# A change to a kernel

A Trainium2 kernel in Tile. Each change is traced through the code before it is run; then its result is given, and at the end why.

## The kernel

This version passes the check below.

~~~python
from contextlib import ExitStack
import concourse.bass as bass
import concourse.tile as tile
from concourse import mybir
from concourse.masks import make_identity
from concourse._compat import with_exitstack
F32 = mybir.dt.float32
AF = mybir.ActivationFunctionType
ALU = mybir.AluOpType
AX = mybir.AxisListType
PSUM = bass.MemoryType.PSUM
H = 20
D = 16
C = 320
E = 512
S = 256
T = 77
NIP = 4
TT = T - NIP
P = 128
KE = E // P
PAD = 32
CP = H * PAD
HALF = 64
CH = (0, 128, 192)
CK = C + HALF
GV = T + D + 1
UNITS = ((0, 0), (0, 1), (1, 0), (1, 1), (2, 0))
NU = 2 * len(UNITS)
LAG = NU + 3
SCALE = D**-0.5
SEM = 0.5
EPS = 1e-12
@with_exitstack
def tile_two_cross_attentions(ctx: ExitStack, tc: tile.TileContext, a: dict, out: bass.AP):
    nc = tc.nc
    x_in, c_in, cip_in = a["x"], a["ctx"], a["ctx_ip"]
    NB = x_in.shape[1] // S
    NP = NB // 2
    S2 = 2 * S
    const = ctx.enter_context(tc.tile_pool(name="const", bufs=1))
    big = ctx.enter_context(tc.tile_pool(name="big", bufs=2))
    sp = ctx.enter_context(tc.tile_pool(name="sp", bufs=2))
    small = ctx.enter_context(tc.tile_pool(name="small", bufs=4))
    psc = ctx.enter_context(tc.tile_pool(name="psc", bufs=2, space=PSUM))
    dram = ctx.enter_context(tc.tile_pool(name="dram", bufs=1, space=bass.MemoryType.DRAM))
    ptr = ctx.enter_context(tc.tile_pool(name="ptr", bufs=2, space=PSUM))
    pms = ctx.enter_context(tc.tile_pool(name="pms", bufs=2, space=PSUM))
    def load_chan(name):
        w = const.tile([P, 3, C], F32, tag=name, name=name)
        nc.vector.memset(w[:HALF, 2, :], 0.0)
        nc.sync.dma_start(w[:, :2, :], a[name][: 2 * P, :].rearrange("(i p) c -> p i c", p=P))
        nc.sync.dma_start(w[HALF:, 2, :], a[name][2 * P :, :])
        return w
    def load_out(name):
        w = const.tile([P, 3, C], F32, tag=name, name=name)
        nc.vector.memset(w[:HALF, 2, :], 0.0)
        for h in range(H):
            r = h % 8 * D + HALF * (h >= 16)
            nc.sync.dma_start(w[r : r + D, h // 8, :], a[name][h * PAD : h * PAD + D, :])
        return w
    def load_ctx_weight(name, into=None):
        w = const.tile([P, KE, C], F32, tag=name, name=name) if into is None else into
        nc.sync.dma_start(w, a[name].rearrange("(k p) c -> p k c", p=P))
        return w
    def load_key_weight(name, into=None):
        w = const.tile([P, KE, CK], F32, tag=name, name=name) if into is None else into
        rows = a[name].rearrange("(k p) c -> p k c", p=P)
        nc.sync.dma_start(w[:, :, :C], rows)
        nc.sync.dma_start(w[:, :, C:], rows[:, :, C - HALF :])
        return w
    def load_bias(name):
        w = const.tile([P, 3], F32, tag=name, name=name)
        for i, c0 in enumerate(CH):
            nc.sync.dma_start(w[:, i : i + 1], a[name][c0 : c0 + P, :])
        return w
    cts, xts = {}, {}
    def load_context(p):
        ct = cts[p] = big.tile([P, KE, 2, T], F32, tag="ct", name=f"ct{p}", bufs=3)
        nc.sync.dma_start(
            ct.rearrange("p k b t -> p k (b t)"),
            c_in[:, 2 * p * T : 2 * (p + 1) * T].rearrange("(k p) t -> p k t", p=P),
        )
    def load_x(p):
        xt = xts[p] = big.tile([P, 3, S2], F32, tag="x", name=f"x{p}", bufs=3)
        for i, c0 in enumerate(CH):
            nc.sync.dma_start(xt[:, i, :], x_in[c0 : c0 + P, p * S2 : (p + 1) * S2])
    wk, wv, wq, wo, bo = [None] * 2, [None] * 2, [None] * 2, [None] * 2, [None] * 2
    wk[0] = load_key_weight("wk0")
    load_context(0)
    load_x(0)
    wq[0], wv[0] = load_chan("wq0"), load_ctx_weight("wv0")
    wkip = big.tile([P, KE, CK], F32, tag="x", name="wkip", bufs=3)
    wvip = big.tile([P, KE, C], F32, tag="x", name="wvip", bufs=3)
    cip = big.tile([P, KE, NIP * NB], F32, tag="q1", name="cip")
    wk[1], wv[1] = load_key_weight("wk1"), load_ctx_weight("wv1")
    load_ctx_weight("wvip1", wvip)
    load_key_weight("wkip1", wkip)
    nc.sync.dma_start(cip, cip_in.rearrange("(k p) t -> p k t", p=P))
    wo[0], bo[0] = load_out("wo0"), load_bias("bo0")
    wq[1] = load_chan("wq1")
    wo[1], bo[1] = load_out("wo1"), load_bias("bo1")
    smask = const.tile([P, 2], F32, tag="smask", name="smask")
    nc.sync.dma_start(smask, a["smask"])
    ident = const.tile([P, P], F32, tag="ident", name="ident")
    make_identity(nc, ident)
    ones = const.tile([P, P], F32, tag="ones", name="ones")
    nc.vector.memset(ones, 1.0)
    def blocks(name, rows, n, width):
        m = const.tile([P, n], F32, tag=name, name=name)
        nc.gpsimd.memset(m, 1.0)
        nc.gpsimd.affine_select(
            out=m[:rows], in_=m[:rows], pattern=[[-width, n]], compare_op=ALU.is_ge,
            fill=0.0, base=0, channel_multiplier=1,
        )
        nc.gpsimd.affine_select(
            out=m[:rows], in_=m[:rows], pattern=[[width, n]], compare_op=ALU.is_ge,
            fill=0.0, base=width - 1, channel_multiplier=-1,
        )
        return m
    head_mask = blocks("head_mask", P, 8, D)
    nc.gpsimd.tensor_add(head_mask[:, :4], head_mask[:, :4], head_mask[:, 4:])
    ip_mask = blocks("ip_mask", H * NIP, H, NIP)
    vpad = [const.tile([T, H // 2, 3, D], F32, tag=f"v{b}", name=f"v{b}") for b in range(2)]
    gv = [const.tile([TT, H, GV], F32, tag=f"gv{b}", name=f"gv{b}") for b in range(2)]
    for b in range(2):
        nc.vector.memset(vpad[b], 0.0)
        nc.vector.memset(gv[b][:, :, GV - 1 :], 1.0)
    vip_rows = dram.tile([NIP * NB, C], F32, tag="vip_rows", name="vip_rows")
    kipT = const.tile([P, 3, NIP * NB], F32, tag="kipT", name="kipT")
    rip = const.tile([P, NIP * NB], F32, tag="rip", name="rip")
    def image_tokens():
        for i in range(3):
            ps = pms.tile([P, 512], F32, tag="ms", name=f"kip_ps{i}")
            for k in range(KE):
                nc.tensor.matmul(
                    ps[:, : NIP * NB], wkip[:, k, i * P : (i + 1) * P], cip[:, k, :],
                    start=(k == 0), stop=(k == KE - 1),
                )
            nc.scalar.copy(kipT[:, i, :], ps[:, : NIP * NB])
        for r0 in range(0, NIP * NB, P):
            n = min(P, NIP * NB - r0)
            ps = pms.tile([P, 512], F32, tag="ms", name=f"vip_ps{r0}")
            for k in range(KE):
                nc.tensor.matmul(
                    ps[:n, :C], cip[:, k, r0 : r0 + n], wvip[:, k, :], start=(k == 0), stop=(k == KE - 1)
                )
            rows = small.tile([P, C], F32, tag="num", name=f"vip_rows{r0}", bufs=2)
            nc.scalar.copy(rows[:n], ps[:n, :C])
            nc.sync.dma_start(vip_rows[r0 : r0 + n, :], rows[:n])
        sq = wkip.rearrange("p k c -> p (k c)")[:, : KE * NIP * NB].rearrange("p (k t) -> p k t", k=KE)
        nc.vector.tensor_mul(sq, cip, cip)
        ps = pms.tile([P, 512], F32, tag="ms", name="ss_ps")
        for k in range(KE):
            nc.tensor.matmul(ps[:, : NIP * NB], ones, sq[:, k, :], start=(k == 0), stop=(k == KE - 1))
        nc.vector.tensor_scalar_max(rip, ps[:, : NIP * NB], EPS * EPS)
        nc.scalar.activation(rip, rip, AF.Sqrt)
        nc.vector.reciprocal(rip, rip)
    kTs, kbds, qs, vips, aTs = {}, {}, {}, {}, {}
    def keys(l, p, i):
        nt = (T, TT)[l]
        if i == 0:
            kTs[l] = big.tile([P, 3, 2, T], F32, tag=f"kT{l}", name=f"kT{l}_{p}", bufs=1)
        kT = kTs[l]
        ps = pms.tile([P, 512], F32, tag="ms", name=f"k_ps{l}_{p}_{i}")
        pv = ps[:, : 2 * nt].rearrange("p (b t) -> p b t", b=2)
        for k in range(KE):
            nc.tensor.matmul(
                pv, wk[l][:, k, i * P : (i + 1) * P], cts[p][:, k, :, :nt], start=(k == 0), stop=(k == KE - 1)
            )
        nc.scalar.copy(kT[:, i, :, :nt], pv)
        if i < 2:
            return
        if l:
            nc.gpsimd.tensor_copy(
                kT[:, :, :, nt:],
                kipT[:, :, 2 * p * NIP : 2 * (p + 1) * NIP].rearrange("p i (b t) -> p i b t", b=2),
            )
    def keys_by_head(l, p, b):
        kbd = kbds[l, b] = big.tile([P, 3, 4, T], F32, tag=f"kbd{l}", name=f"kbd{l}_{p}_{b}")
        full = [P, 3, 4, T]
        nc.gpsimd.tensor_tensor(
            kbd,
            kTs[l][:, :, b, :].unsqueeze(2).broadcast_to(full),
            head_mask[:, :4].unsqueeze(1).unsqueeze(3).broadcast_to(full),
            ALU.mult,
        )
    def values(l, p, b):
        nt = (T, TT)[l]
        ps = pms.tile([P, 512], F32, tag="ms", name=f"v_ps{l}_{p}_{b}")
        for k in range(KE):
            nc.tensor.matmul(
                ps[:nt, :C], cts[p][:, k, b, :nt], wv[l][:, k, :], start=(k == 0), stop=(k == KE - 1)
            )
        if l:
            nc.scalar.copy(
                gv[b][:, :, T : T + D], ps[:nt, :C].rearrange("p (h d) -> p h d", d=D)
            )
            return
        v = ps[:nt, :C].rearrange("p (j e d) -> p j e d", e=2, d=D)
        for e in range(2):
            nc.scalar.copy(vpad[b][:nt, :, 2 * e, :], v[:, :, e, :])
    def image_values(p, b):
        n, r0 = H * NIP, (2 * p + b) * NIP
        vip = vips[p, b] = big.tile([n, C], F32, tag="vip", name=f"vip{p}_{b}", bufs=3)
        for h in range(H):
            nc.sync.dma_start(vip[h * NIP : (h + 1) * NIP, :], vip_rows[r0 : r0 + NIP, :])
        v = vip.rearrange("p (h d) -> p h d", d=D)
        nc.gpsimd.tensor_tensor(v, v, ip_mask[:n].unsqueeze(2).broadcast_to([n, H, D]), ALU.mult)
    def gram(p, b):
        ct = cts[p]
        ps = pms.tile([P, 512], F32, tag="ms", name=f"g_ps{p}_{b}")
        for k in range(KE):
            nc.tensor.matmul(ps[:TT, :T], ct[:, k, b, :TT], ct[:, k, b, :], start=(k == 0), stop=(k == KE - 1))
        g = small.tile([TT, T], F32, tag="gram", name=f"gram{p}_{b}", bufs=2)
        nc.vector.tensor_copy(g[:, :TT], ps[:TT, :TT])
        t0 = (2 * p + b) * NIP
        nc.vector.tensor_mul(g[:, TT:], ps[:TT, TT:T], rip[:TT, t0 : t0 + NIP])
        nc.gpsimd.tensor_copy(gv[b][:, :, :T], g.unsqueeze(1).broadcast_to([TT, H, T]))
    def queries(l, p, m):
        xt = xts[p]
        ps = pms.tile([P, 512], F32, tag="ms", name=f"q_ps{l}_{p}_{m}")
        if m < 2:
            if m == 0:
                qs[l, p] = (
                    big.tile([P, 2, S2], F32, tag=f"q{l}", name=f"q{l}_{p}"),
                    big.tile([P, 2, P], F32, tag=f"qs{l}", name=f"qs{l}_{p}"),
                )
            for i in range(3):
                nc.tensor.matmul(
                    ps, wq[l][:, i, m * P : (m + 1) * P], xt[:, i, :], start=(i == 0), stop=(i == 2)
                )
            nc.scalar.copy(qs[l, p][0][:, m, :], ps)
            return
        for i in range(3):
            for s in range(2):
                nc.tensor.matmul(
                    ps[s * HALF : (s + 1) * HALF, :S].rearrange("p (b t) -> p b t", b=2),
                    wq[l][:, i, C - HALF :],
                    xt[:, i, :].rearrange("p (b s t) -> p b s t", b=2, s=2)[:, :, s, :],
                    start=(i == 0), stop=(i == 2),
                )
        nc.scalar.copy(qs[l, p][1].rearrange("p b t -> p (b t)"), ps[:, :S])
    def project(l, p, m):
        aT, xt = aTs[l, p], xts[p]
        ps = pms.tile([P, 512], F32, tag="ms", name=f"o_ps{l}_{p}_{m}")
        for k in range(3):
            nc.tensor.matmul(ps, wo[l][:, k, CH[m] : CH[m] + P], aT[:, k, :], start=(k == 0), stop=(k == 2))
        nc.vector.scalar_tensor_tensor(
            xt[:, m, :], ps, bo[l][:, m : m + 1], xt[:, m, :], ALU.add, ALU.add
        )
        if l:
            r0, c0 = (HALF, 2 * P) if m == 2 else (0, CH[m])
            nc.sync.dma_start(out[c0 : c0 + P - r0, p * S2 : (p + 1) * S2], xt[r0:, m, :])
    def eight(t, b, u):
        part, s = UNITS[u]
        if part == 2:
            return t[:, b, :, 16:]
        return t[:, b, s, 8 * part : 8 * part + 8].rearrange("p (j g) ... -> p j g ...", j=2)
    stats = {}
    ws, pts = {}, {}
    def scores(l, p, b, u):
        nt = (T, TT)[l]
        name = f"{l}_{p}_{b}{u}"
        part, s = UNITS[u]
        q, kbd = qs[l, p], kbds[l, b]
        if l and (b, u) == (0, 0):
            stats[p] = (
                small.tile([P, 2, 2, H, NIP], F32, tag="att", name=f"att{p}", bufs=2),
                big.tile([P, 2, 2, H, NIP + D + 1], F32, tag="sums", name=f"sums{p}", bufs=2),
                small.tile([P, 2, 2, H], F32, tag="nrm", name=f"nrm{p}", bufs=2),
            )
        ps = psc.tile([P, 2, 512], F32, tag="sc", name=f"sc{name}")
        for j in range(2):
            r0, t0 = j * HALF, b * S + s * P
            rows = q[1][r0 : r0 + HALF, b, :] if part == 2 else q[0][r0 : r0 + HALF, part, t0 : t0 + P]
            nc.tensor.matmul(
                ps[:, j, : 4 * T], rows, kbd[r0 : r0 + HALF, part].rearrange("p g t -> p (g t)"),
                start=True, stop=True,
            )
        sc = ps[:, :, : 4 * T].rearrange("p j (g t) -> p j g t", t=T)
        mx = small.tile([P, 2, 4], F32, tag="mx", name=f"mx{name}")
        nc.vector.tensor_reduce(mx, sc[:, :, :, :nt], AX.X, ALU.max)
        w = ws[l] = sp.tile([P, 2, 4, T], F32, tag=f"w{l}", name=f"w{name}")
        nc.vector.tensor_tensor(
            w[:, :, :, :nt], sc[:, :, :, :nt], mx.unsqueeze(3).broadcast_to([P, 2, 4, nt]), ALU.subtract
        )
        if l:
            nc.scalar.copy(eight(stats[p][0], b, u), sc[:, :, :, nt:])
    def exponential(l):
        wt = ws[l][:, :, :, : (T, TT)[l]]
        nc.scalar.activation(wt, wt, AF.Exp, scale=SCALE)
    def normalize(g):
        w = ws[0]
        sm = small.tile([P, 2, 4], F32, tag="sm", name=f"sm{g}")
        nc.vector.tensor_reduce(sm, w, AX.X, ALU.add)
        nc.vector.reciprocal(sm, sm)
        nc.gpsimd.tensor_tensor(w, w, sm.unsqueeze(3).broadcast_to([P, 2, 4, T]), ALU.mult)
    def transposed(l, p, b, u, w):
        nt = (T, TT)[l]
        part, s = UNITS[u]
        if l:
            pt = pts[l] = sp.tile([TT, 8, P], F32, tag="pt1", name=f"pt1_{p}_{b}_{u}")
        for j in range(2):
            ps = ptr.tile([P, 4, P], F32, tag="tr", name=f"tr{l}_{p}_{b}{u}_{j}")
            for i in range(4):
                nc.tensor.transpose(ps[:nt, i, :], w[:, j, i, :nt], ident)
            if l:
                to = pt[:, 4 * j : 4 * j + 4, :]
            else:
                four, at = (4, j) if part == 2 else (2 * part + j, s)
                if at == 0:
                    pts[0, four] = sp.tile([T, 4, S], F32, tag="pt0", name=f"pt0_{p}_{b}_{four}", bufs=4)
                to = pts[0, four][:, :, at * P : (at + 1) * P]
            nc.scalar.copy(to, ps[:nt])
    def semantics(p, b, u, w):
        _, sums, nrm = stats[p]
        ps = psc.tile([P, 2, 512], F32, tag="sc", name=f"sem{p}_{b}{u}")
        part, _ = UNITS[u]
        for j in range(2):
            for i in range(4):
                h = 16 + i if part == 2 else 8 * part + 4 * j + i
                nc.tensor.matmul(
                    ps[:, j, i * GV : (i + 1) * GV], pts[1][:, 4 * j + i, :], gv[b][:, h, :],
                    start=True, stop=True,
                )
        sm = ps[:, :, : 4 * GV].rearrange("p j (g t) -> p j g t", t=GV)
        nc.scalar.copy(eight(sums, b, u), sm[:, :, :, TT:])
        prod = sp.tile([P, 2, 4, TT], F32, tag="prod", name=f"prod{p}_{b}{u}", bufs=1)
        nc.vector.tensor_tensor(prod, sm[:, :, :, :TT], w[:, :, :, :TT], ALU.mult)
        nc.vector.tensor_reduce(eight(nrm, b, u), prod, AX.X, ALU.add)
    def attend(p, b, parts):
        if (0, p) not in aTs:
            aTs[0, p] = big.tile([P, 3, S2], F32, tag="aT0", name=f"aT0_{p}", bufs=1)
        ps = pms.tile([P, 512], F32, tag="ms", name=f"pv{p}_{b}_{parts[0]}")
        for n, i in enumerate(parts):
            for e in range(2):
                for j in range(4):
                    pair = CH[i] // PAD + j
                    nc.tensor.matmul(
                        ps[j * PAD : (j + 1) * PAD, n * S : (n + 1) * S],
                        vpad[b][:, pair, e : e + 2, :].rearrange("p e d -> p (e d)"),
                        pts[0, pair // 2][:, pair % 2 * 2 + e, :],
                        start=(e == 0), stop=(e == 1),
                    )
        n = len(parts)
        nc.scalar.copy(
            aTs[0, p][:, parts[0] : parts[0] + n, b * S : (b + 1) * S],
            ps[:, : n * S].rearrange("p (n t) -> p n t", n=n),
        )
    recs = {}
    def text_output(p, b):
        sums = stats[p][1]
        if b == 0:
            recs[p] = small.tile([P, 2, 2, H], F32, tag="rec", name=f"rec{p}", bufs=2)
            aTs[1, p] = big.tile([P, 3, S2], F32, tag="aT1", name=f"aT1_{p}", bufs=1)
        rec = recs[p]
        nc.vector.reciprocal(rec[:, b], sums[:, b, :, :, NIP + D])
        an = big.tile([P, 2, H, D], F32, tag="an", name=f"an{p}_{b}", bufs=1)
        for s in range(2):
            nc.gpsimd.tensor_tensor(
                an[:, s], sums[:, b, s, :, NIP : NIP + D],
                rec[:, b, s].unsqueeze(2).broadcast_to([P, H, D]), ALU.mult,
            )
        return an
    def text_transposed(p, b, an):
        for s in range(2):
            ps = ptr.tile([P, 4, P], F32, tag="tr", name=f"atr{p}_{b}{s}")
            for i in range(3):
                nc.tensor.transpose(ps[:, i, :], an[:, s].rearrange("p h d -> p (h d)")[:, CH[i] : CH[i] + P], ident)
            t0 = b * S + s * P
            nc.scalar.copy(aTs[1, p][:, :, t0 : t0 + P], ps[:, :3])
    def image_weights(p):
        att, sums, nrm = stats[p]
        flat = "p b s h -> p (b s h)"
        num = small.tile([P, 2, 2, H, NIP], F32, tag="num", name=f"num{p}", bufs=2)
        n3 = num.rearrange("p b s h t -> p (b s h) t")
        s3, a3 = (t.rearrange("p b s h t -> p (b s h) t") for t in (sums, att))
        r, rec = nrm.rearrange(flat), recs[p].rearrange(flat)
        nc.vector.tensor_mul(r, r, rec)
        nc.vector.tensor_mul(r, r, rec)
        nc.vector.tensor_scalar_max(r, r, EPS * EPS)
        nc.scalar.activation(r, r, AF.Sqrt)
        nc.vector.reciprocal(r, r)
        nc.vector.tensor_mul(r, r, rec)
        full = [P, 4 * H, NIP]
        nc.vector.tensor_mul(n3, s3[:, :, :NIP], r.unsqueeze(2).broadcast_to(full))
        nc.vector.scalar_tensor_tensor(n3, n3, SEM / SCALE, a3, ALU.mult, ALU.add)
        mx = small.tile([P, 4 * H], F32, tag="imx", name=f"imx{p}", bufs=2)
        nc.vector.tensor_reduce(mx, n3, AX.X, ALU.max)
        nc.vector.tensor_sub(n3, n3, mx.unsqueeze(2).broadcast_to(full))
        nc.scalar.activation(n3, n3, AF.Exp, scale=SCALE)
        nc.vector.tensor_reduce(mx, n3, AX.X, ALU.add)
        nc.vector.reciprocal(mx, mx)
        m4 = mx.rearrange("p (b s h) -> p b s h", b=2, s=2)
        nc.vector.tensor_mul(m4, m4, smask.unsqueeze(1).unsqueeze(3).broadcast_to([P, 2, 2, H]))
        nc.vector.tensor_mul(n3, n3, mx.unsqueeze(2).broadcast_to(full))
        return num
    def image_transposed(p, num):
        n = H * NIP
        ps = ptr.tile([P, 4, P], F32, tag="tr", name=f"itr{p}")
        for b in range(2):
            for s in range(2):
                nc.tensor.transpose(ps[:n, 2 * b + s, :], num[:, b, s].rearrange("p h t -> p (h t)"), ident)
        wT = big.tile([n, S2], F32, tag="iwT", name=f"iwT{p}", bufs=1)
        nc.scalar.copy(wT, ps[:n].rearrange("p j t -> p (j t)"))
        return wT
    def image_attend(p, wT, i):
        ps = pms.tile([P, 512], F32, tag="ms", name=f"ipv{p}_{i}")
        for b in range(2):
            nc.tensor.matmul(
                ps[:, b * S : (b + 1) * S], vips[p, b][:, CH[i] : CH[i] + P],
                wT[:, b * S : (b + 1) * S], start=True, stop=True,
            )
        aT = aTs[1, p]
        nc.vector.tensor_add(aT[:, i, :], ps, aT[:, i, :])
    made = {}
    def fillers(k, p):
        f = ([], [])
        def add(half, q, fn, *args):
            if 0 <= q < NP:
                f[half].append((fn, args))
        if k == 0:
            add(0, p - 1, gram, p - 1, 0)
            add(0, p - 1, values, 1, p - 1, 0)
            add(1, p - 1, project, 0, p - 1, 0)
        elif k == 1:
            add(0, p - 1, project, 0, p - 1, 1)
            add(1, p - 1, project, 0, p - 1, 2)
            add(1, p, keys_by_head, 0, p, 1)
        elif k == 2:
            add(0, p - 1, queries, 1, p - 1, 0)
            add(1, p - 1, queries, 1, p - 1, 1)
            add(1, p - 1, queries, 1, p - 1, 2)
        elif k == 3:
            add(0, p + 1, keys, 0, p + 1, 0)
            add(0, p, values, 0, p, 1)
            add(1, p + 1, keys, 0, p + 1, 1)
            add(1, p + 1, keys, 0, p + 1, 2)
        elif k == 4:
            add(0, p - 1, keys_by_head, 1, p - 1, 1)
            add(0, p - 1, gram, p - 1, 1)
            add(0, p - 1, values, 1, p - 1, 1)
            add(1, p - 2, lambda: made.update(wT=image_transposed(p - 2, made["num"])))
            for i in range(3):
                add(1, p - 2, lambda i=i: image_attend(p - 2, made["wT"], i))
        elif k == 5:
            add(0, p - 2, project, 1, p - 2, 0)
            add(1, p - 2, project, 1, p - 2, 1)
        elif k == 6:
            add(0, p - 2, project, 1, p - 2, 2)
            add(1, p + 1, load_x, p + 1)
            add(1, p + 1, keys_by_head, 0, p + 1, 0)
            add(1, p + 1, values, 0, p + 1, 0)
        elif k == 7:
            for i in range(3):
                add(i > 0, p, keys, 1, p, i)
            for b in range(2):
                add(1, p, image_values, p, b)
        elif k == 8:
            add(0, p + 1, queries, 0, p + 1, 0)
            add(1, p, keys_by_head, 1, p, 0)
        else:
            add(0, p + 1, queries, 0, p + 1, 1)
            add(1, p + 1, queries, 0, p + 1, 2)
        return f
    def unit(g):
        return (g // NU, g % NU // len(UNITS), g % len(UNITS)) if 0 <= g < NP * NU else None
    for i in range(3):
        keys(0, 0, i)
    keys_by_head(0, 0, 0)
    values(0, 0, 0)
    for m in range(3):
        queries(0, 0, m)
    image_tokens()
    an = []
    last0 = last1 = None
    for g in range(NP * NU + LAG + 4):
        p, k = divmod(g, NU)
        if k == 0 and p + 1 < NP:
            load_context(p + 1)
        first, second = fillers(k, p)
        now0, now1 = unit(g), unit(g - LAG)
        if now0:
            scores(0, *now0)
        if now1:
            scores(1, *now1)
        if last1:
            transposed(1, *last1)
        if now0:
            exponential(0)
        for fn, args in first:
            fn(*args)
        if last0:
            transposed(0, *last0)
        if now1:
            exponential(1)
        if now0:
            normalize(g)
        for args in an:
            text_transposed(*args)
        an = []
        if last1:
            q, b, u, w = last1
            semantics(q, b, u, w)
            if u == len(UNITS) - 1:
                an.append((q, b, text_output(q, b)))
                if b:
                    made["num"] = image_weights(q)
        if last0:
            q, b, u, _ = last0
            if u == 1:
                attend(q, b, (0,))
            elif u == len(UNITS) - 1:
                attend(q, b, (1, 2))
        for fn, args in second:
            fn(*args)
        last0 = (*now0, ws[0]) if now0 else None
        last1 = (*now1, ws[1]) if now1 else None
def kernel(**inputs):
    import numpy as np
    import concourse.bacc as bacc
    from concourse.bass_utils import run_bass_kernel_spmd
    given = {k: np.asarray(v) for k, v in inputs.items()}
    nb = given["x"].shape[0]
    ctx_rows = given["ctx_2048"].reshape(nb * T, E)
    ip_rows = given["ctx_2048"][:, TT:, :].reshape(nb * NIP, E)
    def padded(w):
        rows = np.zeros((H, PAD, C), w.dtype)
        rows[:, :D] = w.reshape(H, D, C)
        return rows.reshape(CP, C)
    laid = {
        "x": given["x"].reshape(nb * S, C).T,
        "ctx": ctx_rows.T,
        "ctx_ip": ip_rows.T,
        "smask": given["fside_S_0"].reshape(S // P, P).T,
        "wq0": given["L0_xattn_Wq"].T,
        "wk0": given["L0_xattn_Wk"].T,
        "wv0": given["L0_xattn_Wv"].T,
        "wo0": padded(given["L0_xattn_Wo"].T),
        "bo0": given["L0_xattn_bo"].reshape(C, 1),
        "wq1": given["L1_xattn_W_q"],
        "wk1": given["L1_xattn_W_k"],
        "wv1": given["L1_xattn_W_v"],
        "wkip1": given["L1_xattn_W_k_ip"],
        "wvip1": given["L1_xattn_W_v_ip"],
        "wo1": padded(given["L1_xattn_W_out"]),
        "bo1": given["L1_xattn_b_out"].reshape(C, 1),
    }
    nc = bacc.Bacc("TRN2", target_bir_lowering=False, num_devices=1)
    arrays, aps = {}, {}
    for name, v in laid.items():
        v = np.ascontiguousarray(v)
        arrays[f"in_{name}_dram"] = v
        aps[name] = nc.dram_tensor(
            f"in_{name}_dram", v.shape, mybir.dt.from_np(v.dtype), kind="ExternalInput"
        ).ap()
    out = nc.dram_tensor("out_0_dram", (C, nb * S), F32, kind="ExternalOutput").ap()
    with tile.TileContext(nc) as tc:
        tile_two_cross_attentions(tc, aps, out)
    r = run_bass_kernel_spmd(nc, [arrays], core_ids=[0])
    got = r.results[0]["out_0_dram"]
    return np.ascontiguousarray(got.T).reshape(nb, S, C)
~~~

## The check

Each version is built for the chip and then run in the instruction-level simulator with its race detector on. The run must end, and the outputs must be finite and agree with the reference within bounds. A version can fail by a data race, a semaphore race, a deadlock, NaN or inf, wrong values, a read of memory that it has not written, or a refusal by the build. The simulator fills memory that was never written with NaN and refuses most reads of bytes that still belong to an earlier tile. Tile gives a tile its slot at its first write; tiles of one tag take their slots in the order in which the code first writes them, while other ready work may be reordered; a deadlock over slots is found when the kernel is built.

## Change 1, to the kernel above

~~~diff
--- before.py
+++ after.py
@@ -25,6 +25,10 @@
 CH = (0, 128, 192)
 CK = C + HALF
 GV = T + D + 1
+M = 64
+GR = GV - M
+R0, R1 = T - M, TT - M
+SLOTS = H + 4
 UNITS = ((0, 0), (0, 1), (1, 0), (1, 1), (2, 0))
 NU = 2 * len(UNITS)
 LAG = NU + 3
@@ -92,7 +96,7 @@
     wq[0], wv[0] = load_chan("wq0"), load_ctx_weight("wv0")
     wkip = big.tile([P, KE, CK], F32, tag="x", name="wkip", bufs=3)
     wvip = big.tile([P, KE, C], F32, tag="x", name="wvip", bufs=3)
-    cip = big.tile([P, KE, NIP * NB], F32, tag="q1", name="cip")
+    cip = big.tile([P, KE, NIP * NB], F32, tag="q1", name="cip", bufs=1)
     wk[1], wv[1] = load_key_weight("wk1"), load_ctx_weight("wv1")
     load_ctx_weight("wvip1", wvip)
     load_key_weight("wkip1", wkip)
@@ -121,12 +125,30 @@
     head_mask = blocks("head_mask", P, 8, D)
     nc.gpsimd.tensor_add(head_mask[:, :4], head_mask[:, :4], head_mask[:, 4:])
     ip_mask = blocks("ip_mask", H * NIP, H, NIP)
-    vpad = [const.tile([T, H // 2, 3, D], F32, tag=f"v{b}", name=f"v{b}") for b in range(2)]
-    gv = [const.tile([TT, H, GV], F32, tag=f"gv{b}", name=f"gv{b}") for b in range(2)]
+    half = blocks("half", P, 2, M)
+    rest0 = blocks("rest0", 8 * R0, 8, R0)
+    rest1 = const.tile([P, 2, 4], F32, tag="rest1", name="rest1")
+    nc.gpsimd.memset(rest1, 1.0)
+    for sign in (1, -1):
+        nc.gpsimd.affine_select(
+            out=rest1, in_=rest1, pattern=[[-sign * M, 2], [-sign * R1, 4]], compare_op=ALU.is_ge,
+            fill=0.0, base=0 if sign > 0 else R1 - 1, channel_multiplier=sign,
+        )
+    nc.gpsimd.tensor_add(rest1[:, 0], rest1[:, 0], rest1[:, 1])
+    rest1 = rest1[:, 0]
+    gv = [const.tile([P, 3, 4, GV], F32, tag=f"gv{b}", name=f"gv{b}") for b in range(2)]
+    gr = [const.tile([P, 3, 4, GR], F32, tag=f"gr{b}", name=f"gr{b}") for b in range(2)]
     for b in range(2):
-        nc.vector.memset(vpad[b], 0.0)
-        nc.vector.memset(gv[b][:, :, GV - 1 :], 1.0)
+        nc.vector.memset(gv[b][:, :, :, GV - 1 :], 1.0)
+        nc.vector.memset(gr[b], 0.0)
+        nc.gpsimd.tensor_copy(
+            gr[b][:, :, :, GR - 1 :], rest1.unsqueeze(1).unsqueeze(3).broadcast_to([P, 3, 4, 1])
+        )
+    parts1 = [const.tile([P, 5, 2, M], F32, tag=f"parts1{i}", name=f"parts1{i}") for i in range(2)]
+    for t in parts1:
+        nc.vector.memset(t[:, 4], 0.0)
     vip_rows = dram.tile([NIP * NB, C], F32, tag="vip_rows", name="vip_rows")
+    v_rows = {}
     kipT = const.tile([P, 3, NIP * NB], F32, tag="kipT", name="kipT")
     rip = const.tile([P, NIP * NB], F32, tag="rip", name="rip")
     def image_tokens():
@@ -185,21 +207,77 @@
             head_mask[:, :4].unsqueeze(1).unsqueeze(3).broadcast_to(full),
             ALU.mult,
         )
+    def value_rows(i):
+        r0 = i * P
+        n = min(P, NB * T - r0)
+        cf = sp.tile([P, KE, P], F32, tag="cf", name=f"cf{i}", bufs=1)
+        nc.sync.dma_start(cf[:, :, :n], c_in[:, r0 : r0 + n].rearrange("(k p) t -> p k t", p=P))
+        rows = sp.tile([P, 2, C], F32, tag="vs", name=f"vs{i}", bufs=1)
+        for l in range(2):
+            ps = pms.tile([P, 512], F32, tag="ms", name=f"v_ps{l}_{i}")
+            for k in range(KE):
+                nc.tensor.matmul(ps[:n, :C], cf[:, k, :n], wv[l][:, k, :], start=(k == 0), stop=(k == KE - 1))
+            nc.scalar.copy(rows[:n, l, :], ps[:n, :C])
+        v_rows[i] = dram.tile([P, 2, C], F32, tag="v_rows", name=f"v_rows{i}", bufs=8)
+        nc.sync.dma_start(v_rows[i][:n], rows[:n])
+    def from_rows(to, l, p, b, t0, t1):
+        r0 = (2 * p + b) * T
+        at, end = r0 + t0, r0 + t1
+        while at < end:
+            i, r = divmod(at, P)
+            n = min(P - r, end - at)
+            o = at - r0 - t0
+            nc.sync.dma_start(to[o : o + n, :], v_rows[i][r : r + n, l, :])
+            at += n
+    v0s = {}
     def values(l, p, b):
         nt = (T, TT)[l]
-        ps = pms.tile([P, 512], F32, tag="ms", name=f"v_ps{l}_{p}_{b}")
-        for k in range(KE):
-            nc.tensor.matmul(
-                ps[:nt, :C], cts[p][:, k, b, :nt], wv[l][:, k, :], start=(k == 0), stop=(k == KE - 1)
-            )
+        rem = nt - M
+        vm = small.tile([P, C], F32, tag="vm", name=f"vm{l}_{p}_{b}", bufs=2)
+        vr = small.tile([P, C], F32, tag="vr", name=f"vr{l}_{p}_{b}", bufs=2)
+        for e in range(2):
+            from_rows(vm[e * M : (e + 1) * M, :], l, p, b, 0, M)
+        for i in range(8):
+            r = i // 4 * M + i % 4 * rem if l else i * rem
+            from_rows(vr[r : r + rem, :], l, p, b, M, nt)
         if l:
-            nc.scalar.copy(
-                gv[b][:, :, T : T + D], ps[:nt, :C].rearrange("p (h d) -> p h d", d=D)
+            full = [M, 2, 4, D]
+            for j in range(2):
+                rows = slice(j * M, (j + 1) * M)
+                m, r = (
+                    t[rows, : 16 * D].rearrange("p (i j g d) -> p j i g d", j=2, g=4, d=D)[:, j] for t in (vm, vr)
+                )
+                nc.gpsimd.tensor_copy(gv[b][rows, :2, :, T : T + D], m)
+                nc.gpsimd.tensor_tensor(
+                    gr[b][rows, :2, :, T - M : T - M + D], r,
+                    rest1[rows].unsqueeze(1).unsqueeze(3).broadcast_to(full), ALU.mult,
+                )
+            m, r = (t[:, 16 * D :].rearrange("p (g d) -> p g d", d=D) for t in (vm, vr))
+            nc.gpsimd.tensor_copy(gv[b][:, 2, :, T : T + D], m)
+            nc.gpsimd.tensor_tensor(
+                gr[b][:, 2, :, T - M : T - M + D], r, rest1.unsqueeze(2).broadcast_to([P, 4, D]), ALU.mult
             )
             return
-        v = ps[:nt, :C].rearrange("p (j e d) -> p j e d", e=2, d=D)
-        for e in range(2):
-            nc.scalar.copy(vpad[b][:nt, :, 2 * e, :], v[:, :, e, :])
+        v0, vr0 = v0s[b] = (
+            small.tile([P, H // 2, 2, D], F32, tag="v0", name=f"v0_{p}_{b}", bufs=2),
+            small.tile([8 * rem, SLOTS, D], F32, tag="vr0", name=f"vr0_{p}_{b}", bufs=2),
+        )
+        nc.gpsimd.tensor_tensor(
+            v0, vm.rearrange("p (j e d) -> p j e d", e=2, d=D),
+            half.unsqueeze(1).unsqueeze(3).broadcast_to([P, H // 2, 2, D]), ALU.mult,
+        )
+        n = 8 * rem
+        v = vr[:n].rearrange("p (h d) -> p h d", d=D)
+        nc.gpsimd.tensor_tensor(
+            vr0[:, :16].rearrange("p (i g) d -> p i g d", g=8),
+            v[:, :16].rearrange("p (i g) d -> p i g d", g=8),
+            rest0[:n].unsqueeze(1).unsqueeze(3).broadcast_to([n, 2, 8, D]), ALU.mult,
+        )
+        nc.gpsimd.tensor_tensor(
+            vr0[:, 16:].rearrange("p (i g) d -> p i g d", g=4),
+            v[:, 16:].unsqueeze(1).broadcast_to([n, 2, 4, D]),
+            rest0[:n].rearrange("p (i g) -> p i g", g=4).unsqueeze(3).broadcast_to([n, 2, 4, D]), ALU.mult,
+        )
     def image_values(p, b):
         n, r0 = H * NIP, (2 * p + b) * NIP
         vip = vips[p, b] = big.tile([n, C], F32, tag="vip", name=f"vip{p}_{b}", bufs=3)
@@ -212,18 +290,34 @@
         ps = pms.tile([P, 512], F32, tag="ms", name=f"g_ps{p}_{b}")
         for k in range(KE):
             nc.tensor.matmul(ps[:TT, :T], ct[:, k, b, :TT], ct[:, k, b, :], start=(k == 0), stop=(k == KE - 1))
-        g = small.tile([TT, T], F32, tag="gram", name=f"gram{p}_{b}", bufs=2)
-        nc.vector.tensor_copy(g[:, :TT], ps[:TT, :TT])
-        t0 = (2 * p + b) * NIP
-        nc.vector.tensor_mul(g[:, TT:], ps[:TT, TT:T], rip[:TT, t0 : t0 + NIP])
-        nc.gpsimd.tensor_copy(gv[b][:, :, :T], g.unsqueeze(1).broadcast_to([TT, H, T]))
+        r = rip[:TT, (2 * p + b) * NIP : (2 * p + b + 1) * NIP]
+        g = small.tile([P, T], F32, tag="gram", name=f"gram{p}_{b}", bufs=2)
+        rows = small.tile([TT, R0], F32, tag="gram_rest", name=f"gram_rest{p}_{b}", bufs=2)
+        nc.scalar.copy(g[:M, :M], ps[:M, :M])
+        nc.scalar.copy(rows[:, :R1], ps[:TT, M:TT])
+        nc.vector.tensor_mul(rows[:, R1:], ps[:TT, TT:T], r)
+        nc.gpsimd.tensor_scalar_mul(g[:M, M:TT], rows[:M, :R1], 2.0)
+        nc.gpsimd.tensor_copy(g[:M, TT:], rows[:M, R1:])
+        nc.sync.dma_start(g[M:, :], g[:M, :])
+        gx = small.tile([P, R0], F32, tag="gram_x", name=f"gram_x{p}_{b}", bufs=2)
+        for i in range(8):
+            r0 = i // 4 * M + i % 4 * R1
+            nc.sync.dma_start(gx[r0 : r0 + R1, :], rows[M:TT, :])
+        nc.gpsimd.tensor_copy(
+            gv[b][:, :, :, :T], g.unsqueeze(1).unsqueeze(1).broadcast_to([P, 3, 4, T])
+        )
+        full = [P, 3, 4, R0]
+        nc.gpsimd.tensor_tensor(
+            gr[b][:, :, :, :R0], gx.unsqueeze(1).unsqueeze(1).broadcast_to(full),
+            rest1.unsqueeze(1).unsqueeze(3).broadcast_to(full), ALU.mult,
+        )
     def queries(l, p, m):
         xt = xts[p]
         ps = pms.tile([P, 512], F32, tag="ms", name=f"q_ps{l}_{p}_{m}")
         if m < 2:
             if m == 0:
                 qs[l, p] = (
-                    big.tile([P, 2, S2], F32, tag=f"q{l}", name=f"q{l}_{p}"),
+                    big.tile([P, 2, S2], F32, tag=f"q{l}", name=f"q{l}_{p}", bufs=1),
                     big.tile([P, 2, P], F32, tag=f"qs{l}", name=f"qs{l}_{p}"),
                 )
             for i in range(3):
@@ -287,62 +381,115 @@
         )
         if l:
             nc.scalar.copy(eight(stats[p][0], b, u), sc[:, :, :, nt:])
-    def exponential(l):
-        wt = ws[l][:, :, :, : (T, TT)[l]]
-        nc.scalar.activation(wt, wt, AF.Exp, scale=SCALE)
+    def exponential(l, g):
+        w = ws[l]
+        if not l:
+            nc.scalar.activation(w, w, AF.Exp, scale=SCALE)
+            return
+        two = ws[l] = parts1[g % 2]
+        nc.scalar.activation(two[:, :4].rearrange("p i j t -> p j i t"), w[:, :, :, :M], AF.Exp, scale=SCALE)
+        nc.scalar.activation(
+            two[:, 4, :, : 4 * R1].rearrange("p j (i t) -> p j i t", t=R1), w[:, :, :, M:TT], AF.Exp, scale=SCALE
+        )
     def normalize(g):
         w = ws[0]
         sm = small.tile([P, 2, 4], F32, tag="sm", name=f"sm{g}")
         nc.vector.tensor_reduce(sm, w, AX.X, ALU.add)
         nc.vector.reciprocal(sm, sm)
-        nc.gpsimd.tensor_tensor(w, w, sm.unsqueeze(3).broadcast_to([P, 2, 4, T]), ALU.mult)
+        two = ws[0] = sp.tile([P, 8 * T], F32, tag="parts0", name=f"parts0_{g}")
+        w, sm = (t.rearrange("p j g ... -> p (j g) ...") for t in (w, sm))
+        for t0, t1 in ((0, M), (M, T)):
+            nc.gpsimd.tensor_tensor(
+                two[:, 8 * t0 : 8 * t1].rearrange("p (h t) -> p h t", h=8), w[:, :, t0:t1],
+                sm.unsqueeze(2).broadcast_to([P, 8, t1 - t0]), ALU.mult,
+            )
     def transposed(l, p, b, u, w):
-        nt = (T, TT)[l]
+        n = P if l else 8 * R0
         part, s = UNITS[u]
+        flat = w.rearrange("p i j t -> p (i j t)") if l else w
+        ps = ptr.tile([P, 4, P], F32, tag="tr", name=f"tr{l}_{p}_{b}{u}")
+        pr = ptr.tile([P, 4, P], F32, tag="tr", name=f"rtr{l}_{p}_{b}{u}")
+        for i in range(4):
+            nc.tensor.transpose(ps[:, i, :], flat[:, i * P : (i + 1) * P], ident)
+        nc.tensor.transpose(pr[:n, 0, :], flat[:, 4 * P : 4 * P + n], ident)
         if l:
-            pt = pts[l] = sp.tile([TT, 8, P], F32, tag="pt1", name=f"pt1_{p}_{b}_{u}")
-        for j in range(2):
-            ps = ptr.tile([P, 4, P], F32, tag="tr", name=f"tr{l}_{p}_{b}{u}_{j}")
-            for i in range(4):
-                nc.tensor.transpose(ps[:nt, i, :], w[:, j, i, :nt], ident)
-            if l:
-                to = pt[:, 4 * j : 4 * j + 4, :]
-            else:
-                four, at = (4, j) if part == 2 else (2 * part + j, s)
-                if at == 0:
-                    pts[0, four] = sp.tile([T, 4, S], F32, tag="pt0", name=f"pt0_{p}_{b}_{four}", bufs=4)
-                to = pts[0, four][:, :, at * P : (at + 1) * P]
-            nc.scalar.copy(to, ps[:nt])
+            pts[1] = (
+                sp.tile([P, 4, P], F32, tag="pt1", name=f"pt1_{p}_{b}_{u}"),
+                sp.tile([n, P], F32, tag="pr1", name=f"pr1_{p}_{b}_{u}"),
+            )
+            nc.scalar.copy(pts[1][0], ps)
+            nc.scalar.copy(pts[1][1], pr[:n, 0, :])
+            return
+        if s == 0:
+            pts[0, part] = (
+                sp.tile([P, 4, S], F32, tag="pt0", name=f"pt0_{p}_{b}_{part}", bufs=3),
+                sp.tile([n, S], F32, tag="pr0", name=f"pr0_{p}_{b}_{part}", bufs=3),
+            )
+        pt, rt = pts[0, part]
+        if part == 2:
+            nc.scalar.copy(
+                pt[:, :2, :].rearrange("p l (s t) -> p s l t", s=2), ps.rearrange("p (s l) t -> p s l t", s=2)
+            )
+        else:
+            nc.scalar.copy(pt[:, :, s * P : (s + 1) * P], ps)
+        nc.scalar.copy(rt[:, s * P : (s + 1) * P], pr[:n, 0, :])
     def semantics(p, b, u, w):
         _, sums, nrm = stats[p]
+        pt, rt = pts[1]
         ps = psc.tile([P, 2, 512], F32, tag="sc", name=f"sem{p}_{b}{u}")
         part, _ = UNITS[u]
+        for i in range(4):
+            for j in range(2):
+                rows = slice(j * M, (j + 1) * M)
+                nc.tensor.matmul(
+                    ps[:, j, i * GV : (i + 1) * GV], pt[rows, i, :], gv[b][rows, part, i, :],
+                    start=(i == 0), stop=False,
+                )
         for j in range(2):
-            for i in range(4):
-                h = 16 + i if part == 2 else 8 * part + 4 * j + i
-                nc.tensor.matmul(
-                    ps[:, j, i * GV : (i + 1) * GV], pts[1][:, 4 * j + i, :], gv[b][:, h, :],
-                    start=True, stop=True,
-                )
+            rows = slice(j * M, j * M + 4 * R1)
+            nc.tensor.matmul(
+                ps[:, j, : 4 * GV].rearrange("p (g d) -> p g d", d=GV)[:, :, M:], rt[rows, :], gr[b][rows, part],
+                start=False, stop=True,
+            )
         sm = ps[:, :, : 4 * GV].rearrange("p j (g t) -> p j g t", t=GV)
         nc.scalar.copy(eight(sums, b, u), sm[:, :, :, TT:])
         prod = sp.tile([P, 2, 4, TT], F32, tag="prod", name=f"prod{p}_{b}{u}", bufs=1)
-        nc.vector.tensor_tensor(prod, sm[:, :, :, :TT], w[:, :, :, :TT], ALU.mult)
+        nc.vector.tensor_tensor(
+            prod[:, :, :, :M], sm[:, :, :, :M], w[:, :4].rearrange("p i j t -> p j i t"), ALU.mult
+        )
+        nc.vector.tensor_tensor(
+            prod[:, :, :, M:], sm[:, :, :, M:TT],
+            w[:, 4, :, : 4 * R1].rearrange("p j (i t) -> p j i t", t=R1), ALU.mult,
+        )
         nc.vector.tensor_reduce(eight(nrm, b, u), prod, AX.X, ALU.add)
     def attend(p, b, parts):
         if (0, p) not in aTs:
             aTs[0, p] = big.tile([P, 3, S2], F32, tag="aT0", name=f"aT0_{p}", bufs=1)
         ps = pms.tile([P, 512], F32, tag="ms", name=f"pv{p}_{b}_{parts[0]}")
+        vm, vr = v0s[b]
         for n, i in enumerate(parts):
-            for e in range(2):
-                for j in range(4):
-                    pair = CH[i] // PAD + j
-                    nc.tensor.matmul(
-                        ps[j * PAD : (j + 1) * PAD, n * S : (n + 1) * S],
-                        vpad[b][:, pair, e : e + 2, :].rearrange("p e d -> p (e d)"),
-                        pts[0, pair // 2][:, pair % 2 * 2 + e, :],
-                        start=(e == 0), stop=(e == 1),
-                    )
+            pairs = range(CH[i] // PAD, CH[i] // PAD + 4)
+            def place(j, t0=0, nt=S):
+                return ps[j * PAD : (j + 1) * PAD, n * S + t0 : n * S + t0 + nt]
+            for j, pair in enumerate(pairs):
+                nc.tensor.matmul(
+                    place(j), vm[:, pair].rearrange("p e d -> p (e d)"), pts[0, pair // 4][0][:, pair % 4, :],
+                    start=(n == 0), stop=False,
+                )
+            for s in range(2):
+                for j, pair in enumerate(pairs):
+                    if pair >= 8:
+                        s0 = 2 * pair + 4 * s
+                        nc.tensor.matmul(
+                            place(j, s * P, P), vr[:, s0 : s0 + 2].rearrange("p e d -> p (e d)"),
+                            pts[0, 2][1][:, :P], start=False,
+                            stop=(n == len(parts) - 1 and s == 1),
+                        )
+                    elif s == 0:
+                        nc.tensor.matmul(
+                            place(j), vr[:, 2 * pair : 2 * pair + 2].rearrange("p e d -> p (e d)"),
+                            pts[0, pair // 4][1], start=False, stop=(n == len(parts) - 1),
+                        )
         n = len(parts)
         nc.scalar.copy(
             aTs[0, p][:, parts[0] : parts[0] + n, b * S : (b + 1) * S],
@@ -423,6 +570,7 @@
         if k == 0:
             add(0, p - 1, gram, p - 1, 0)
             add(0, p - 1, values, 1, p - 1, 0)
+            add(0, p, rows_for, p + 1)
             add(1, p - 1, project, 0, p - 1, 0)
         elif k == 1:
             add(0, p - 1, project, 0, p - 1, 1)
@@ -464,11 +612,15 @@
             add(0, p + 1, queries, 0, p + 1, 1)
             add(1, p + 1, queries, 0, p + 1, 2)
         return f
+    def rows_for(p):
+        while len(v_rows) * P < min(NB, 2 * (p + 1)) * T:
+            value_rows(len(v_rows))
     def unit(g):
         return (g // NU, g % NU // len(UNITS), g % len(UNITS)) if 0 <= g < NP * NU else None
     for i in range(3):
         keys(0, 0, i)
     keys_by_head(0, 0, 0)
+    rows_for(0)
     values(0, 0, 0)
     for m in range(3):
         queries(0, 0, m)
@@ -488,13 +640,13 @@
         if last1:
             transposed(1, *last1)
         if now0:
-            exponential(0)
+            exponential(0, g)
         for fn, args in first:
             fn(*args)
         if last0:
             transposed(0, *last0)
         if now1:
-            exponential(1)
+            exponential(1, g)
         if now0:
             normalize(g)
         for args in an:
~~~

### Trace

1. The diff, hunk by hunk.
   - Constants: M=64, GR=30, R0=13, R1=9, SLOTS=24.
   - Tag `q1` gets bufs=1 (`cip`).
   - `vpad` goes. New constants are `half`, `rest0`, `rest1`, `gv` as [128,3,4,94], `gr` as [128,3,4,30] and two `parts1` [128,5,2,64].
   - `value_rows` and `from_rows` are new: values for both layers go to DRAM tiles `v_rows` (bufs=8) and come back by DMA.
   - `values` fills `vm` and `vr` (tags bufs=2), then `gv`/`gr` or `v0`/`vr0`.
   - `gram` gains `rows`, `g` on 128 partitions, and `gx`.
   - `queries`: `q{l}` gets bufs=1.
   - `exponential`, `normalize` and `transposed` repack weights as 64-token chunks plus a rest.
   - `semantics` and `attend` accumulate main and rest matmuls in one bank.
   - `rows_for` is called in the prologue and at k=0.

2. Masks. `rest0` comes from `blocks("rest0", 104, 8, 13)`, which memsets all 128 partitions. `rest1` keeps 0 <= p-64j-9i <= 8, and the two j halves are added. So `rest1[p, i]` is 1 on partitions 9i..9i+8 and 64+9i..64+9i+8, and 0 on 36..63 and 100..127. All of its bytes are written.

3. Does q bufs=1 stall? Tile `q0_{p+1}` is first written by `queries(0, p+1, 0)` at k=8. The scores of unit 8 (part 1) are issued before the fillers there, and unit 9 is part 2, which reads `q[1]`, tag `qs0`, still with 2 slots. For l=1, the last scores of pair p come at g=10p+22, ahead of `queries(1, p+1, 0)` in the same iteration. `cip` is last read in `image_tokens`, before the first `q1` write. No cycle appears.

4. Accumulation in `semantics`. Bank j gets i=0 with start=True, and the PSUM page says that clears the bits of the whole bank over the written quadrants. Columns i*94 for i=1..3 then find clear bits and overwrite. The rest matmul adds onto columns 64..93 of each group. Rows 0..63 feed only bank 0 and rows 64..127 only bank 1, so no bank takes two row tiles. The rest uses rows 0..35 and 64..99. This closes.

5. Accumulation in `attend`. Each j is its own quadrant, and `start=(n == 0)` clears it once. For parts (1,2), n=1 lands on columns 256..511 with clear bits. Pairs 8 and 9 take two rest matmuls, over columns 0..127 and 128..255, with slots 16.. and 20... Row order (4s+g)*13+t in `pr` matches the `rest0` mask on the two copies. Arithmetic agrees.

6. Gram algebra. Columns 0..63 carry G_aa w_a. Columns 64..72 carry 2 G_ba w_a + G_bb w_b. Multiplying by w and summing gives the quadratic form. Image columns come unscaled from both parts. Consistent.

7. `parts1`: chunk 4 of each j uses 36 of 64 columns, and `nc.vector.memset(t[:, 4], 0.0)` covers the rest, so the fifth transpose reads written bytes. The g%2 alternation leaves the tile read by `semantics` one iteration later untouched.

8. `v_rows`: `rows_for(0)` makes blocks 0 and 1 (256 rows) for 154 needed. Reads of row (2p+b)*77+t stay inside the loaded n rows. About 4 to 5 blocks are live over three pairs.

9. `vr` for l=0: r = i*13 for i in 0..7, 13 rows each, covers 0..103. The readers use `vr[:n]` with n=104. Every byte read there is written.

10. `vr` for l=1: rem = 9, and r = i//4*64 + i%4*9 gives 0, 9, 18, 27, 64, 73, 82, 91. Written partitions are 0..35 and 64..99. Is the gap read? `t[rows, : 16 * D]` with rows = slice(0,64) goes to `nc.gpsimd.tensor_tensor(gr[b][rows, :2, ...], r, rest1[rows]...)`, so partitions 36..63 are read, and 100..127 for j=1. The part-2 line reads all 128 partitions of `vr`. Nothing in `values` memsets `vr`. Tag `vr` has two slots, used by the earlier l=0 tiles: partitions 36..63 of the slot carry rows of an earlier `vr`, and 104..127 were written by none. The mask multiplies only after the read, and a zero mask does not turn NaN into 0 either.

11. The same in `gram`. `gx` is [128,13]; eight DMAs write `gx[r0 : r0 + R1, :]` at the same eight r0. The reader is `gx.unsqueeze(1).unsqueeze(1).broadcast_to(full)` with full = [P,3,4,13]: all 128 partitions. Partitions 36..63 and 100..127 of tag `gram_x` have no writer anywhere. The first call is `gram(0, 0)` at p=1, k=0, just before `values(1, 0, 0)` in the filler list; no condition skips it. Does the result reach the output? `gr` rows 36..63 would hold NaN, while the rest matmul takes `gr[b][rows, part]` with rows 0..35 and 64..99 only. So the product is not spread, but the read itself has happened.

12. The other new tiles. `g`: the top half is written by the scalar copy of columns 0..63, the multiply into 64..72 and the copy into 73..76; the lower half by DMA from the top. `rows` is written on [:73, :13]. `v0` reads `vm`, filled by two 64-row copies. `rt` for part 2 is read only in its first 128 columns, which are written.

13. Legality and space. The GpSimd operands added (`rows`, `g`, `gx`, `vm`, `vr`) are all in SBUF; PSUM is read by ScalarE and VectorE. Space: about +28 KiB in new tiles against about -22 KiB removed, on a total roughly 180 KiB; well under the limit.

14. Weighing. Accumulation, slot order and algebra hold. The unwritten partitions of `gx` and `vr` are read on every schedule and at every pair. The masked NaN rows do not enter a matmul, so the expected first failure is the read itself, at the first `gram`/`values(1)` of pair 0, rather than bad numbers.

Verdict before the run: it reads memory that it has not written, or goes out of bounds (chance of passing: 8 in 100).

### Result

The version read memory that it had not written, or went out of bounds.

~~~text
RuntimeError: Attempt to read data for sbuf tensor vr1_0_0_819 (id: 130) accessed memory that's potentially conflicting with
  - vr0_0_1_454 (line 237, id: 74)
~~~

## Trying a fix

Step 10 found it: `vr1_0_0` is the l=1 tile of tag `vr` for pair 0, b=0, and `vr0_0_1` is an earlier l=0 tile whose bytes its unwritten partitions 36..63 still hold. Step 11 names the same slip in `gx`. Both gaps need a write first.

~~~diff
--- before.py
+++ after.py
@@ -236,4 +236,6 @@
         vm = small.tile([P, C], F32, tag="vm", name=f"vm{l}_{p}_{b}", bufs=2)
         vr = small.tile([P, C], F32, tag="vr", name=f"vr{l}_{p}_{b}", bufs=2)
+        if l:
+            nc.vector.memset(vr, 0.0)
         for e in range(2):
             from_rows(vm[e * M : (e + 1) * M, :], l, p, b, 0, M)
@@ -301,4 +303,5 @@
         nc.sync.dma_start(g[M:, :], g[:M, :])
         gx = small.tile([P, R0], F32, tag="gram_x", name=f"gram_x{p}_{b}", bufs=2)
+        nc.vector.memset(gx, 0.0)
         for i in range(8):
             r0 = i // 4 * M + i % 4 * R1
~~~

Each memset writes all 128 partitions before the row DMAs replace 0..35 and 64..99, so every byte the masked products read belongs to the current tile and the gaps stay finite. No tile or slot is added. The memset becomes the first write of its tile, in unchanged tag order. The remaining risk is a second fault in the accumulation or the algebra that the early stop hid, though steps 4 to 6 find those sound. Chance of passing: 82 in 100.

The patched version passed the check.

The run confirms that zeroing `vr` and `gx` before their row DMAs is enough for the check; the patched version was not run on a chip. The patch removes the read of unwritten bytes. By the code the rest matmul never read the rows of `gr` made from them, so no value that reaches the output changes, and the patch only quiets the check. The DMAs into each tile now wait for its memset. Limiting the masked products to rows `j * M` to `j * M + 4 * R1` is another place to mend it, which was not run. No run tested the `gx` memset alone.

## Why change 1 failed

The deciding rule, that most reads of bytes that still belong to an earlier tile are refused, comes from the checker's description, and the message shows that this read is one of them. Before the change `values` copied only `ps[:nt, :C]` and `g` was a fully written `[TT, T]` tile.

On a chip the stale bytes would reach only `gr` rows 36..63 and 100..127. The rest matmul takes `slice(j * M, j * M + 4 * R1)`, so by the code only the checker objects.

The trace in hindsight. The forecast made before the first run was right, and step 10 decided it; it leaves out that partitions 100..103 of the reused slot also carry rows of an earlier `vr`. Step 13 is false: "about +28 KiB in new tiles against about -22 KiB removed". Before padding the new tiles are 32,664 bytes (31.9 KiB), and shrinkage and removals come to 26,240 bytes (25.6 KiB) if `cip` fits in 4096 bytes; the net of about 6 KiB holds. Its "roughly 180 KiB; well under the limit" is false too: by the printed shapes and slot counts the SBUF tiles of the failing version come to 208,000 bytes (203.1 KiB) per partition before padding, plus 64 NB bytes for `kipT` and `rip` (NB is not printed), against about 208 KiB usable by the SBUF page of the Trainium skill, so the margin was thin. The patched version adds no tile and was built. Step 11's `gx` read is a real second fault by the code, but the message names only `vr`; whether it would be refused was not run, because the patched version closes both gaps at once. Steps 4, 5 and 6 hold. The first result settles that the checker objects to the read despite the later zero mask.

To carry over. When a tile filled by several partial DMAs is then read by a whole-partition masked instruction, compare the written partition ranges with the read ones: a zero mask applied after the read does not excuse the gap, and a reused tag makes it another tile's bytes.
